# A change to a kernel

A Trainium2 kernel in raw Bass. Each change is traced through the code before it is run; then its result is given, and at the end why.

## The inputs

From the reference program:

~~~python
kernel_name = 'mk_dlrm_tower_d1_rec_r8_55f27a'
~~~

The reference program's inputs, by name, type and shape:

~~~text
r_dense_proj: float32 [2048, 128]
ids: int32 [2048, 26]
tbl_0: float32 [1000, 128]
tbl_1: float32 [1000, 128]
tbl_2: float32 [12500, 128]
tbl_3: float32 [1000, 128]
tbl_4: float32 [1250, 128]
tbl_5: float32 [125000, 128]
tbl_6: float32 [1250, 128]
tbl_7: float32 [12500, 128]
tbl_8: float32 [1000, 128]
tbl_9: float32 [1250, 128]
tbl_10: float32 [12500, 128]
tbl_11: float32 [1000, 128]
tbl_12: float32 [12500, 128]
tbl_13: float32 [1000, 128]
tbl_14: float32 [1250, 128]
tbl_15: float32 [1000, 128]
tbl_16: float32 [1250, 128]
tbl_17: float32 [12500, 128]
tbl_18: float32 [1000, 128]
tbl_19: float32 [12500, 128]
tbl_20: float32 [1000, 128]
tbl_21: float32 [1250, 128]
tbl_22: float32 [12500, 128]
tbl_23: float32 [1250, 128]
tbl_24: float32 [1000, 128]
tbl_25: float32 [1000, 128]
W_top1: float32 [607, 512]
b_top1: float32 [512]
W_top2: float32 [512, 256]
b_top2: float32 [256]
W_top3: float32 [256, 1]
~~~

## The kernel

This version passes the check below.

~~~python
from contextlib import ExitStack
import numpy as np
import concourse.bass as bass
from concourse import mybir
F32 = mybir.dt.float32
F32R = mybir.dt.float32r
I32 = mybir.dt.int32
ACT = mybir.ActivationFunctionType
ALU = mybir.AluOpType
P = 128
D = 128
TABLES = 26
VECS = TABLES + 1
LOOKUPS = 8
LOOK_ROWS = 1000
LOOK_K = 125
LOOK_CH = LOOK_ROWS // LOOK_K
UNIT_CH = LOOK_CH // 2
LOAD_K = LOOK_K // 16 * 16
RAWS = 4
SLOTS = 4
GATHERS = TABLES - LOOKUPS
ROWS = 1 + GATHERS
ROW = 28
HALF = ROW // 2
FOLD = HALF - 1
QUAD = 32
PAIRS = VECS * (VECS - 1) // 2
CHUNKS = 3
CHUNK = PAIRS // CHUNKS
GROUP = 4
GROUPS = -(-ROWS // GROUP)
DVE_GROUPS = (2,)
ACT_GROUPS = (0, 1, 3, 4)
PARTS = LOOKUPS // 2
GRAM_PARTS = tuple(QUAD * n // PARTS for n in range(PARTS + 1))
H1, H2 = 512, 256
def pair_rows(fields):
    vector = [0] + [1 + f for f in fields]
    rows = []
    for i in range(FOLD):
        for p in range(VECS):
            a, b = (p, i + HALF) if p < i + HALF else (i, p - FOLD)
            a, b = sorted((vector[a], vector[b]))
            rows.append(a * VECS - a * (a + 1) // 2 + b - a - 1)
    return np.array(rows)
def build(nc, dense, ids, look_ids, tables, look_tables, w1_dense, w1_pairs, b1, w2, b2, w3,
          fold_mask, identity, row_numbers, out):
    batch = dense.shape[0]
    tiles = batch // P
    pairs = tiles // 2
    assert tiles % 2 == 0 and pairs >= 3 and len(tables) == GATHERS and GROUPS == 5
    PAIR = 2 * P
    with ExitStack() as ctx:
        def sb(name, shape, dt=F32):
            return ctx.enter_context(nc.sbuf_tensor(name, shape, dt))
        def psum(name, shape):
            return ctx.enter_context(nc.psum_tensor(name, shape, F32))
        def sem(name):
            return ctx.enter_context(nc.semaphore(name))
        ids_sb = [sb(f"ids{j}", [P, GATHERS], I32) for j in range(2)]
        vecs = [sb(f"vecs{j}", [P, ROWS, D]) for j in range(2)]
        vecs_T = [sb(f"vecs_T{j}", [D, P, ROW]) for j in range(2)]
        raw = [sb(f"raw{k}", [P, LOOK_CH * D]) for k in range(RAWS)]
        look_hi = sb("look_hi", [LOOK_K, LOOKUPS, LOOK_CH, D], F32R)
        look_lo = sb("look_lo", [LOOK_K, LOOKUPS, LOOK_CH, D], F32R)
        assert LOOKUPS % 2 == 0 and LOOKUPS % SLOTS == 0
        STEP_IDS = LOOKUPS // 2
        step_ids = [sb(f"step_ids{a}", [P, STEP_IDS, PAIR], I32) for a in range(2)]
        onehot = sb("onehot", [LOOK_K, SLOTS, UNIT_CH, PAIR], F32R)
        looked = sb("looked", [D, LOOKUPS, PAIR])
        row_no = sb("row_no", [P, LOOK_CH])
        gram_rows = sb("gram_rows", [P, 2, FOLD, QUAD])
        pair_rows_sb = sb("pair_rows_sb", [P, PAIRS])
        block_ip = pair_rows_sb[:, :].rearrange("p (i m) -> p i m", i=FOLD)
        dense_T = sb("dense_T", [D, PAIR])
        pairs_T = sb("pairs_T", [P, CHUNKS, PAIR])
        h1_T = sb("h1_T", [P, H1 // P, PAIR])
        h2_T = raw[0][:, 0:H2 // P * PAIR].rearrange("p (c b) -> p c b", c=H2 // P)
        y_row = raw[1][0:1, 0:PAIR]
        w1_sb = sb("w1_sb", [P, 1 + CHUNKS, H1])
        w2_sb = sb("w2_sb", [P, H1 // P, H2])
        b2_sb = sb("b2_sb", [P, H2 // P])
        w3_sb = sb("w3_sb", [P, H2 // P])
        ident = sb("ident", [P, P])
        mask = sb("mask", [P, FOLD, FOLD], I32)
        vec_dve = psum("vec_dve", [P, GROUP, P])
        vec_act = [psum(f"vec_act{j}", [P, GROUP, P]) for j in range(2)]
        gram = psum("gram", [P, QUAD, QUAD])
        small = psum("small", [P, 512])
        hid1 = psum("hid1", [P, 2, PAIR])
        look_bank = psum("look_ps", [D, 512])
        look_ps = [look_bank[:, 0:PAIR], vec_dve[:, :, :].rearrange("p v b -> p (v b)")[:, 0:PAIR]]
        pairs_ps = small[:, 0:CHUNKS * P].rearrange("p (c b) -> p c b", c=CHUNKS)
        hid2 = small[:, :].rearrange("p (c b) -> p c b", c=H2 // P)
        y_ps = small[0:1, 0:PAIR]
        hid1_bank = hid1[:, :, :].rearrange("p o b -> p (o b)")
        pairs_end = [bank[:, 0:CHUNKS * P].rearrange("p (c b) -> p c b", c=CHUNKS) for bank in (look_bank, hid1_bank)]
        gram_banks = gram[:, :, :].rearrange("p g n -> p (g n)")
        vec_banks = [bank[:, :, :].rearrange("p v b -> p (v b)") for bank in (*vec_act, vec_dve)]
        hid1_end = [look_bank[:, 0:PAIR], gram_banks[:, 0:PAIR], gram_banks[:, 512:512 + PAIR], vec_banks[0][:, 0:PAIR]]
        hid2_end = [small[:, 0:PAIR], vec_banks[1][:, 0:PAIR]]
        y_end = vec_banks[2][0:1, 0:PAIR]
        def raw_table(f):
            return raw[f % RAWS][0:LOOK_K, :].rearrange("p (c d) -> p c d", c=LOOK_CH)
        w1_dense_raw = raw[0][:, 0:2 * H1].rearrange("p (c n) -> p c n", c=2)
        ids_in = [sem(f"ids_in{j}") for j in range(2)]
        dense_in = [sem(f"dense_in{j}") for j in range(2)]
        gathered = [sem(f"gathered{j}") for j in range(2)]
        gathered_end = [sem(f"gathered_end{q}") for q in range(GROUPS)]
        step_ids_in = [sem(f"step_ids_in{a}") for a in range(2)]
        table_in = [sem(f"table_in{n}") for n in range(LOOKUPS)]
        table_high, table_split = sem("table_high"), sem("table_split")
        w1_dense_in = sem("w1_dense_in")
        onehot_made, onehot_used, looked_up, merged = sem("onehot_made"), sem("onehot_used"), sem("looked_up"), sem("merged")
        gather_begun, fold_begun = sem("gather_begun"), sem("fold_begun")
        half_gram = sem("half_gram")
        ident_in, weights_in, mask_in, row_no_in = sem("ident_in"), sem("weights_in"), sem("mask_in"), sem("row_no_in")
        dve_set, w1d_summed = sem("dve_set"), sem("w1d_summed")
        turned_dve, turned_act = sem("turned_dve"), sem("turned_act")
        copied_dve, copied_act = sem("copied_dve"), sem("copied_act")
        dense_copied = sem("dense_copied")
        gram_ready, gram_turned = sem("gram_ready"), sem("gram_turned")
        half_turned, half_copied, folded = sem("half_turned"), sem("half_copied"), sem("folded")
        pairs_ready, pairs_copied = sem("pairs_ready"), sem("pairs_copied")
        h1_ready, h1_copied = sem("h1_ready"), sem("h1_copied")
        h2_ready, h2_copied = sem("h2_ready"), sem("h2_copied")
        y_ready, y_copied, y_out = sem("y_ready"), sem("y_copied"), sem("y_out")
        def at(n):
            return bass.ds(n * P, P)
        def positive(n):
            return not isinstance(n, int) or n > 0
        FIRST_TURN = 4
        def units(a):
            return [(i, (a * LOOKUPS + i) // 2, (a * LOOKUPS + i) % 2) for i in range(LOOKUPS)]
        with nc.Block() as block:
            @block.sync
            def _(sp):
                def load_ids(t, j, n):
                    if positive(n):
                        sp.wait_ge(gathered[j], 16 * GATHERS * n)
                    sp.dma_start(ids_sb[j][:, :], ids[at(t), :]).then_inc(ids_in[j], 16)
                def load_dense(t, j):
                    if positive(t - 1):
                        sp.wait_ge(turned_act, len(ACT_GROUPS) * (t - 1))
                    sp.dma_start(vecs[j][:, 0, :], dense[at(t), :]).then_inc(dense_in[j], 16)
                def load_step(s, a, pair):
                    if positive(s - 1):
                        sp.wait_ge(onehot_made, LOOKUPS * (s - 1))
                    first = a * LOOKUPS // 2
                    src = look_ids[first:first + STEP_IDS, bass.ds(pair * PAIR, PAIR)]
                    sp.dma_start(step_ids[a][:, :, :],
                                 src.unsqueeze(0).broadcast_to([P, STEP_IDS, PAIR])).then_inc(step_ids_in[a], 16)
                def load_table(f):
                    if f >= RAWS:
                        sp.wait_ge(table_split, f - RAWS + 1)
                    src = look_tables[f].rearrange("(p c) d -> p c d", c=LOOK_CH)
                    for rows in (slice(0, LOAD_K), slice(LOAD_K, LOOK_K)):
                        sp.dma_start(raw_table(f)[rows], src[rows]).then_inc(table_in[f], 16)
                def load_weight(dst, src):
                    sp.dma_start(dst, src).then_inc(weights_in, 16)
                load_ids(0, 0, 0)
                sp.dma_start(row_no[:, :], row_numbers).then_inc(row_no_in, 16)
                load_step(0, 0, 0)
                load_table(0)
                load_ids(1, 1, 0)
                sp.dma_start(ident[:, :], identity).then_inc(ident_in, 16)
                load_table(1)
                load_dense(0, 0)
                load_table(2)
                load_step(1, 1, 0)
                load_dense(1, 1)
                load_table(3)
                sp.dma_start(mask[:, :, :].rearrange("p i q -> p (i q)"), fold_mask).then_inc(mask_in, 16)
                load_weight(b2_sb[:, :], b2)
                load_weight(w3_sb[:, :], w3)
                for f in range(4, LOOKUPS):
                    load_table(f)
                load_step(2, 0, 1)
                load_ids(2, 0, 1)
                load_weight(w1_sb[0:CHUNK, 1:3, :], w1_pairs[0:2 * CHUNK, :].rearrange("(c k) n -> k c n", k=CHUNK))
                load_weight(w1_sb[0:CHUNK, 3, :], w1_pairs[2 * CHUNK:3 * CHUNK, :])
                load_weight(w1_sb[CHUNK:CHUNK + 1, 3, :], b1)
                load_step(3, 1, 1)
                load_dense(2, 0)
                load_ids(3, 1, 1)
                load_weight(w2_sb[:, :, :], w2.rearrange("(c k) n -> k c n", k=P))
                sp.wait_ge(table_split, RAWS + 1)
                sp.dma_start(w1_dense_raw, w1_dense.rearrange("(c k) n -> k c n", k=D)).then_inc(w1_dense_in, 16)
                load_dense(3, 1)
                with sp.Fori(2, pairs) as r:
                    load_step(2 * r, 0, r)
                    load_ids(2 * r, 0, r)
                    load_step(2 * r + 1, 1, r)
                    load_dense(2 * r, 0)
                    load_ids(2 * r + 1, 1, r)
                    load_dense(2 * r + 1, 1)
                sp.wait_ge(y_out, 16 * (pairs + 1))
            @block.gpsimd
            def _(pool):
                def gather(t, j, n, by_group=False):
                    if positive(t - 1):
                        pool.wait_ge(turned_act, len(ACT_GROUPS) * (t - 1))
                    pool.wait_ge(ids_in[j], 16 * n)
                    pool.sem_inc(gather_begun, 1)
                    for k in range(GATHERS):
                        if k == GATHERS // 2 and positive(t - 1):
                            pool.wait_ge(half_gram, t - 1)
                            pool.sem_inc(gather_begun, 1)
                        nc.gpsimd.indirect_dma_start(
                            out=vecs[j][:, 1 + k, :], out_offset=None, in_=tables[k],
                            in_offset=bass.IndirectOffsetOnAxis(ap=ids_sb[j][:, k:k + 1], axis=0),
                        ).then_inc(gathered_end[(1 + k) // GROUP] if by_group else gathered[j], 16)
                gather(0, 0, 1)
                gather(1, 1, 1)
                with pool.Fori(1, pairs - 1) as r:
                    gather(2 * r, 0, r + 1)
                    gather(2 * r + 1, 1, r + 1)
                gather(tiles - 2, 0, pairs)
                gather(tiles - 1, 1, pairs, by_group=True)
            @block.tensor
            def _(pe):
                def turn_group(t, j, q, looked_before):
                    if q in DVE_GROUPS:
                        n = len(DVE_GROUPS) * t + DVE_GROUPS.index(q)
                        bank, ready, copied, free = vec_dve, turned_dve, copied_dve, n
                        pe.wait_ge(looked_up, looked_before)
                    else:
                        k = ACT_GROUPS.index(q)
                        n = len(ACT_GROUPS) * t + k
                        bank, ready, copied, free = vec_act[k % 2], turned_act, copied_act, n - 1
                    if positive(free):
                        pe.wait_ge(copied, free)
                    for v in range(q * GROUP, min(ROWS, (q + 1) * GROUP)):
                        last = nc.tensor.transpose(bank[:, v - q * GROUP, :], vecs[j][:, v, :], ident[:, :])
                    last.then_inc(ready, 1)
                def look_up(s, a, pair, i, turned=0):
                    _, f, half = units(a)[i]
                    bank = look_ps[f % 2]
                    if isinstance(pair, int) and pair == 0 and half == 0:
                        pe.wait_ge(table_split, f + 1)
                    pe.wait_ge(onehot_made, LOOKUPS * s + i + 1)
                    if half == 0 and positive(LOOKUPS * pair + f - 1):
                        pe.wait_ge(looked_up, LOOKUPS * pair + f - 1)
                    if half == 0 and f % 2 == 1 and positive(turned):
                        pe.wait_ge(copied_dve, len(DVE_GROUPS) * turned)
                    for c in range(UNIT_CH):
                        ch = half * UNIT_CH + c
                        nc.tensor.matmul(bank, look_hi[:, f, ch, :], onehot[:, i % SLOTS, c, :],
                                         start=ch == 0, stop=False)
                        last = nc.tensor.matmul(bank, look_lo[:, f, ch, :], onehot[:, i % SLOTS, c, :],
                                                start=False, stop=ch == LOOK_CH - 1)
                    last.then_inc(onehot_used, 1)
                def pairs_out(t, bank=pairs_ps):
                    pe.wait_ge(folded, t + 1)
                    if positive(t):
                        pe.wait_ge(pairs_copied, t)
                    for c in range(CHUNKS):
                        last = nc.tensor.transpose(
                            bank[0:CHUNK, c, :],
                            pair_rows_sb[:, c * CHUNK:(c + 1) * CHUNK], ident[:, :])
                    last.then_inc(pairs_ready, 1)
                def layer1_operands(o):
                    cols = slice(o * P, (o + 1) * P)
                    operands = [(w1_sb[:, 0, cols], dense_T[:, :])]
                    for c in range(CHUNKS):
                        k = CHUNK + (c == CHUNKS - 1)
                        operands.append((w1_sb[0:k, 1 + c, cols], pairs_T[0:k, c, :]))
                    return operands
                def layer2_operand(o, c):
                    return w2_sb[:, c, o * P:(o + 1) * P], h1_T[:, c, :]
                def layer1(m, half):
                    if half == 0:
                        pe.wait_ge(pairs_copied, 2 * m + 2)
                        pe.wait_ge(dense_copied, 2 * m + 2)
                    if half == 1:
                        pe.wait_ge(h1_copied, 2 * m + 1)
                    for o in range(2):
                        for c, operand in enumerate(layer1_operands(2 * half + o)):
                            last = nc.tensor.matmul(hid1[:, o, :], *operand, start=c == 0, stop=c == CHUNKS)
                    last.then_inc(h1_ready, 1)
                def layer2_begin(m, t):
                    pe.wait_ge(h1_copied, 2 * m + 1)
                    pe.wait_ge(pairs_copied, t)
                    for c in range(H1 // P // 2):
                        nc.tensor.matmul(hid2[:, 0, :], *layer2_operand(0, c), start=c == 0, stop=False)
                def layer2_end(m):
                    pe.wait_ge(h1_copied, 2 * m + 2)
                    for o in range(H2 // P):
                        for c in range(H1 // P // 2 if o == 0 else 0, H1 // P):
                            last = nc.tensor.matmul(hid2[:, o, :], *layer2_operand(o, c),
                                                 start=c == 0, stop=c == H1 // P - 1)
                    last.then_inc(h2_ready, 1)
                def layer2(m, t):
                    layer2_begin(m, t)
                    layer2_end(m)
                def layer3(m):
                    pe.wait_ge(h2_copied, m + 1)
                    for c in range(H2 // P):
                        last = nc.tensor.matmul(y_ps, w3_sb[:, c:c + 1], h2_T[:, c, :],
                                                start=c == 0, stop=c == H2 // P - 1)
                    last.then_inc(y_ready, 1)
                def gram_part(j, part):
                    for g in range(GRAM_PARTS[part], GRAM_PARTS[part + 1]):
                        for s in range(P // QUAD):
                            v = vecs_T[j][:, s * QUAD + g, :]
                            last = nc.tensor.matmul(
                                gram[s * QUAD:s * QUAD + VECS, g, 0:2 * FOLD], v[:, 0:VECS],
                                v.rearrange("d (h n) -> d h n", h=2)[:, :, 0:FOLD], start=True, stop=True)
                    return last
                def turn_rows(t, j, pair, looked_before):
                    pe.wait_ge(dense_in[j], 16 * (pair + 1))
                    pe.wait_ge(gathered[j], 16 * GATHERS * (pair + 1))
                    for q in range(GROUPS):
                        turn_group(t, j, q, looked_before)
                def wait_for_vecs(t):
                    pe.wait_ge(copied_dve, len(DVE_GROUPS) * (t + 1))
                    pe.wait_ge(copied_act, len(ACT_GROUPS) * (t + 1))
                    pe.wait_ge(merged, t + 1)
                    if positive(t):
                        pe.wait_ge(gram_turned, t)
                def tile(t, j, pair, first=False, mlp=True, look=True):
                    def unit(i):
                        if look:
                            look_up(t + 2, j, pair + 1, i, t + 1)
                    if not first:
                        ahead = LOOKUPS // 2 * (t + 2) if look else LOOKUPS * pairs
                        turn_rows(t, j, pair, ahead)
                        pairs_out(t - 1)
                    if not look:
                        wait_for_vecs(t)
                        for part in range(PARTS):
                            last = gram_part(j, part)
                        last.then_inc(gram_ready, 1)
                        layer1(pair - 1, 0)
                        return
                    for i in range(4):
                        unit(i)
                    if mlp and j == 0:
                        layer1(pair - 1, 0)
                    if mlp and j == 1:
                        layer2(pair - 1, t)
                    wait_for_vecs(t)
                    for part in range(PARTS // 2):
                        last = gram_part(j, part)
                    last.then_inc(half_gram, 1)
                    unit(4)
                    unit(5)
                    if mlp and j == 0:
                        layer1(pair - 1, 1)
                    if mlp and j == 1:
                        layer3(pair - 1)
                    unit(6)
                    unit(7)
                    for part in range(PARTS // 2, PARTS):
                        last = gram_part(j, part)
                    last.then_inc(gram_ready, 1)
                pe.wait_ge(ident_in, 16)
                pe.wait_ge(dve_set, 3)
                for i in range(LOOKUPS):
                    if i == FIRST_TURN:
                        turn_rows(0, 0, 0, FIRST_TURN // 2)
                    look_up(0, 0, 0, i, 1 if i >= FIRST_TURN else 0)
                for i in range(LOOKUPS):
                    look_up(1, 1, 0, i, 1)
                tile(0, 0, 0, first=True, mlp=False)
                tile(1, 1, 0, mlp=False)
                pe.wait_ge(w1d_summed, 1)
                pe.wait_ge(weights_in, 6 * 16)
                with pe.Fori(1, pairs - 1) as r:
                    tile(2 * r, 0, r)
                    tile(2 * r + 1, 1, r)
                tile(tiles - 2, 0, pairs - 1, look=False)
                last = tiles - 1
                pe.wait_ge(dense_in[1], 16 * pairs)
                for q in range(GROUPS):
                    if q == 3:
                        pairs_out(last - 1, bank=pairs_end[0])
                        layer1(pairs - 2, 1)
                    first, end = max(1, q * GROUP), min(ROWS, (q + 1) * GROUP)
                    pe.wait_ge(gathered_end[q], 16 * (end - first))
                    turn_group(last, 1, q, LOOKUPS * pairs)
                layer2_begin(pairs - 2, last - 1)
                wait_for_vecs(last)
                for part in range(PARTS):
                    end = gram_part(1, part)
                end.then_inc(gram_ready, 1)
                layer2_end(pairs - 2)
                pairs_out(last, bank=pairs_end[1])
                pe.wait_ge(dense_copied, tiles)
                pe.wait_ge(gram_turned, tiles)
                pe.wait_ge(pairs_copied, last)
                end_ops = [layer1_operands(o) for o in range(H1 // P)]
                for o in range(H1 // P):
                    nc.tensor.matmul(hid1_end[o], *end_ops[o][0], start=True, stop=False)
                layer3(pairs - 2)
                pe.wait_ge(pairs_copied, tiles)
                for o in range(H1 // P):
                    for c in range(1, 1 + CHUNKS):
                        end = nc.tensor.matmul(hid1_end[o], *end_ops[o][c], start=False, stop=c == CHUNKS)
                    end.then_inc(h1_ready, 1)
                pe.wait_ge(y_copied, pairs - 1)
                for c, o in ((0, 0), (0, 1), (1, 0), (1, 1), (2, 0), (3, 0), (2, 1), (3, 1)):
                    if o == 0:
                        pe.wait_ge(h1_copied, 2 * (pairs - 1) + c + 1)
                    end = nc.tensor.matmul(hid2_end[o], *layer2_operand(o, c), start=c == 0, stop=c == H1 // P - 1)
                    if c == H1 // P - 1:
                        end.then_inc(h2_ready, 1)
                for c in range(H2 // P):
                    pe.wait_ge(h2_copied, pairs - 1 + c + 1)
                    end = nc.tensor.matmul(y_end, w3_sb[:, c:c + 1], h2_T[:, c, :],
                                           start=c == 0, stop=c == H2 // P - 1)
                end.then_inc(y_ready, 1)
            def copy_group(engine_copy, bank, j, q):
                lo, hi = q * GROUP, min(ROWS, (q + 1) * GROUP)
                return engine_copy(vecs_T[j][:, :, lo:hi].rearrange("d b v -> d v b"), bank[:, 0:hi - lo, :])
            @block.vector
            def _(dve):
                def turn(t):
                    dve.wait_ge(gram_ready, t + 1)
                    nc.vector.transpose(gram_rows[:, :, :, :].rearrange("p h n m -> p (h n m)"),
                                        gram[:, :, 0:2 * FOLD].rearrange("p g n -> p n g")).then_inc(gram_turned, 1)
                    dve.wait_ge(gram_turned, t + 1)
                    if positive(t):
                        dve.wait_ge(pairs_ready, t)
                    nc.vector.tensor_copy(block_ip, gram_rows[:, 1, :, 0:VECS]).then_inc(half_copied, 1)
                    dve.wait_ge(half_copied, t + 1)
                    dve.sem_inc(fold_begun, 1)
                    nc.vector.copy_predicated(block_ip[:, :, HALF:VECS], mask[:, :, :],
                                              gram_rows[:, 0, :, 1:HALF]).then_inc(folded, 1)
                def copy(t, j, k):
                    dve.wait_ge(turned_dve, len(DVE_GROUPS) * t + k + 1)
                    copy_group(nc.vector.tensor_copy, vec_dve, j, DVE_GROUPS[k]).then_inc(copied_dve, 1)
                def make_unit(s, a, i, f, half):
                    if positive(LOOKUPS * s + i + 1 - SLOTS):
                        dve.wait_ge(onehot_used, LOOKUPS * s + i + 1 - SLOTS)
                    for c in range(UNIT_CH):
                        ch = half * UNIT_CH + c
                        last = nc.vector.tensor_scalar(
                            onehot[:, i % SLOTS, c, :], step_ids[a][0:LOOK_K, f - a * LOOKUPS // 2, :],
                            row_no[0:LOOK_K, ch:ch + 1], None, ALU.is_equal)
                    last.then_inc(onehot_made, 1)
                def take_low(f):
                    dve.wait_ge(table_high, f + 1)
                    nc.vector.tensor_tensor(look_lo[:, f, :, :], raw_table(f), look_hi[:, f, :, :].bitcast(F32),
                                            ALU.subtract).then_inc(table_split, 1)
                def tile(t, j, pair, first=False, look=True):
                    made = units(j)
                    def unit(i):
                        if look:
                            make_unit(t + 2, j, *made[i])
                    if look:
                        dve.wait_ge(step_ids_in[j], 16 * (pair + 2))
                    for i in range(3):
                        unit(i)
                    if not first:
                        turn(t - 1)
                        copy(t, j, 0)
                    for i in range(3, LOOKUPS):
                        unit(i)
                nc.vector.memset(gram[:, 0:16, :], 0.0).then_inc(dve_set, 1)
                nc.vector.memset(gram[:, 16:32, :], 0.0).then_inc(dve_set, 1)
                nc.vector.memset(pairs_T[96:P, CHUNKS - 1, :], 1.0).then_inc(dve_set, 1)
                dve.wait_ge(row_no_in, 16)
                for s in range(2):
                    dve.wait_ge(step_ids_in[s], 16)
                    for i, f, half in units(s):
                        if s == 0 and i == FIRST_TURN + 2:
                            copy(0, 0, 0)
                        make_unit(s, s, i, f, half)
                        if half == 1:
                            take_low(f)
                tile(0, 0, 0, first=True)
                dve.wait_ge(w1_dense_in, 16)
                nc.vector.tensor_tensor(w1_sb[:, 0, :], w1_dense_raw[:, 0, :], w1_dense_raw[:, 1, :],
                                        ALU.add).then_inc(w1d_summed, 1)
                dve.wait_ge(mask_in, 16)
                tile(1, 1, 0)
                with dve.Fori(1, pairs - 1) as r:
                    tile(2 * r, 0, r)
                    tile(2 * r + 1, 1, r)
                tile(tiles - 2, 0, pairs - 1, look=False)
                last = tiles - 1
                turn(last - 1)
                copy(last, 1, 0)
                def turn_half(h):
                    return nc.vector.transpose(gram_rows[:, h, :, :].rearrange("p n m -> p (n m)"),
                                               gram[:, :, h * FOLD:(h + 1) * FOLD].rearrange("p g n -> p n g"))
                dve.wait_ge(gram_ready, tiles)
                turn_half(1).then_inc(half_turned, 1)
                turn_half(0).then_inc(gram_turned, 1)
                dve.wait_ge(gram_turned, tiles)
                dve.wait_ge(half_copied, tiles)
                dve.sem_inc(fold_begun, 1)
                nc.vector.copy_predicated(block_ip[:, :, HALF:VECS], mask[:, :, :],
                                          gram_rows[:, 0, :, 1:HALF]).then_inc(folded, 1)
            @block.scalar
            def _(act):
                def copy(t, j, k):
                    bank = vec_act[k % 2]
                    act.wait_ge(turned_act, len(ACT_GROUPS) * t + k + 1)
                    if k == 0 and positive(t - 1):
                        act.wait_ge(dense_copied, t - 1)
                    copy_group(nc.scalar.copy, bank, j, ACT_GROUPS[k]).then_inc(copied_act, 1)
                def copy_dense(t, j, copied):
                    act.wait_ge(copied_act, copied)
                    nc.scalar.copy(dense_T[:, j * P:(j + 1) * P], vecs_T[j][:, :, 0]).then_inc(dense_copied, 1)
                def copy_pairs(t, j, bank=pairs_ps):
                    act.wait_ge(pairs_ready, t + 1)
                    nc.scalar.copy(pairs_T[0:CHUNK, :, j * P:(j + 1) * P], bank[0:CHUNK, :, :]).then_inc(pairs_copied, 1)
                def relu1(m, half):
                    act.wait_ge(h1_ready, 2 * m + half + 1)
                    nc.scalar.activation(h1_T[:, 2 * half:2 * half + 2, :], hid1[:, :, :], ACT.Relu).then_inc(h1_copied, 1)
                def relu2(m):
                    act.wait_ge(h2_ready, m + 1)
                    nc.scalar.activation(h2_T[:, 0, :], hid2[:, 0, :], ACT.Relu, bias=b2_sb[:, 0:1])
                    nc.scalar.activation(h2_T[:, 1, :], hid2[:, 1, :], ACT.Relu,
                                         bias=b2_sb[:, 1:2]).then_inc(h2_copied, 1)
                def result(m, bank=y_ps):
                    act.wait_ge(y_ready, m + 1)
                    act.wait_ge(y_out, 16 * (m + 1))
                    nc.scalar.copy(y_row, bank).then_inc(y_copied, 1)
                    act.wait_ge(y_copied, m + 1)
                    act.dma_start(out[0:1, bass.ds(m * PAIR, PAIR)], y_row).then_inc(y_out, 16)
                def take_looked(s, a, pair, i):
                    _, f, half = units(a)[i]
                    if half == 1:
                        if f == 0 and positive(pair):
                            act.wait_ge(merged, 2 * pair)
                        act.wait_ge(onehot_used, LOOKUPS * s + i + 1)
                        nc.scalar.copy(looked[:, f, :], look_ps[f % 2]).then_inc(looked_up, 1)
                def merge(t, j, pair):
                    act.wait_ge(looked_up, LOOKUPS * (pair + 1))
                    nc.scalar.copy(vecs_T[j][:, :, ROWS:VECS].rearrange("d b v -> d v b"),
                                   looked[:, :, j * P:(j + 1) * P]).then_inc(merged, 1)
                def copies(t, j):
                    for k in range(len(ACT_GROUPS)):
                        copy(t, j, k)
                def dense_pair(pair):
                    copy_dense(2 * pair, 0, len(ACT_GROUPS) * 2 * pair + 1)
                    copy_dense(2 * pair + 1, 1, len(ACT_GROUPS) * (2 * pair + 1) + 1)
                def tile(t, j, pair, first=False, mlp=True, look=True):
                    def unit(i):
                        if look:
                            take_looked(t + 2, j, pair + 1, i)
                    if j == 0:
                        merge(t, 0, pair)
                    if not first:
                        copies(t, j)
                        copy_pairs(t - 1, 1 - j)
                    if j == 0:
                        merge(t + 1, 1, pair)
                    else:
                        dense_pair(pair)
                    for i in range(4):
                        unit(i)
                    if mlp and j == 0:
                        relu1(pair - 1, 0)
                    if mlp and j == 1:
                        relu2(pair - 1)
                    unit(4)
                    unit(5)
                    if mlp and j == 0 and look:
                        relu1(pair - 1, 1)
                    if mlp and j == 1:
                        result(pair - 1)
                    unit(6)
                    unit(7)
                def take_high(f):
                    act.wait_ge(table_in[f], 2 * 16)
                    nc.scalar.copy(look_hi[:, f, :, :], raw_table(f)).then_inc(table_high, 1)
                act.sem_inc(y_out, 16)
                ahead = LOOKUPS // 2
                for k in range(ahead):
                    take_high(k)
                for s in range(2):
                    for i, f, half in units(s):
                        if s == 0 and i == FIRST_TURN:
                            copies(0, 0)
                        take_looked(s, s, 0, i)
                        if half == 1 and f + ahead < LOOKUPS:
                            take_high(f + ahead)
                tile(0, 0, 0, first=True, mlp=False)
                act.wait_ge(dve_set, 3)
                act.wait_ge(weights_in, 6 * 16)
                tile(1, 1, 0, mlp=False)
                with act.Fori(1, pairs - 1) as r:
                    tile(2 * r, 0, r)
                    tile(2 * r + 1, 1, r)
                tile(tiles - 2, 0, pairs - 1, look=False)
                last = tiles - 1
                copy(last, 1, 0)
                copy(last, 1, 1)
                relu1(pairs - 2, 1)
                copy(last, 1, 2)
                copy(last, 1, 3)
                copy_pairs(last - 1, 0, pairs_end[0])
                dense_pair(pairs - 1)
                act.wait_ge(half_turned, 1)
                act.wait_ge(pairs_ready, last)
                nc.scalar.copy(block_ip, gram_rows[:, 1, :, 0:VECS]).then_inc(half_copied, 1)
                relu2(pairs - 2)
                copy_pairs(last, 1, pairs_end[1])
                result(pairs - 2)
                for o in range(H1 // P):
                    act.wait_ge(h1_ready, 2 * (pairs - 1) + o + 1)
                    nc.scalar.activation(h1_T[:, o, :], hid1_end[o], ACT.Relu).then_inc(h1_copied, 1)
                for o in range(H2 // P):
                    act.wait_ge(h2_ready, pairs - 1 + o + 1)
                    nc.scalar.activation(h2_T[:, o, :], hid2_end[o], ACT.Relu, bias=b2_sb[:, o:o + 1]).then_inc(h2_copied, 1)
                result(pairs - 1, y_end)
def kernel(**inputs):
    import concourse.bacc as bacc
    from concourse.bass_utils import run_bass_kernel_spmd
    nc = bacc.Bacc("TRN2", target_bir_lowering=False, num_devices=1)
    w1 = np.asarray(inputs["W_top1"])
    dense = np.ascontiguousarray(inputs["r_dense_proj"])
    ids = np.asarray(inputs["ids"])
    small = [f for f in range(TABLES) if inputs[f"tbl_{f}"].shape[0] == LOOK_ROWS][:LOOKUPS]
    large = [f for f in range(TABLES) if f not in small]
    arrays = {
        "dense": dense,
        "ids": np.ascontiguousarray(ids[:, large]),
        "look_ids": np.ascontiguousarray(ids[:, small].T),
        "w1_dense": np.ascontiguousarray(np.concatenate([w1[0:D], w1[D + PAIRS:]], axis=0)),
        "w1_pairs": np.ascontiguousarray(w1[D:D + PAIRS][pair_rows(large + small)]),
        "b1": np.ascontiguousarray(np.asarray(inputs["b_top1"]).reshape(1, H1)),
        "w2": np.ascontiguousarray(inputs["W_top2"]),
        "b2": np.ascontiguousarray(np.asarray(inputs["b_top2"]).reshape(H2 // P, P).T),
        "w3": np.ascontiguousarray(np.asarray(inputs["W_top3"]).reshape(H2 // P, P).T),
        "fold_mask": np.ascontiguousarray(np.broadcast_to(
            np.triu(np.ones((FOLD, FOLD), np.int32)).reshape(1, -1), (P, FOLD * FOLD))),
        "identity": np.eye(P, dtype=np.float32),
        "row_numbers": np.arange(P * LOOK_CH, dtype=np.float32).reshape(P, LOOK_CH),
    }
    for f in range(TABLES):
        arrays[f"tbl_{f}"] = np.ascontiguousarray(inputs[f"tbl_{f}"])
    ap = {name: nc.dram_tensor(name, a.shape, mybir.dt.from_np(a.dtype), kind="ExternalInput").ap()
          for name, a in arrays.items()}
    out = nc.dram_tensor("y", (1, dense.shape[0]), F32, kind="ExternalOutput").ap()
    build(nc, ap["dense"], ap["ids"], ap["look_ids"], [ap[f"tbl_{f}"] for f in large],
          [ap[f"tbl_{f}"] for f in small], ap["w1_dense"], ap["w1_pairs"], ap["b1"], ap["w2"], ap["b2"],
          ap["w3"], ap["fold_mask"], ap["identity"], ap["row_numbers"], out)
    r = run_bass_kernel_spmd(nc, [arrays], core_ids=[0])
    return r.results[0]["y"].reshape(dense.shape[0], 1)
~~~

## The check

Each version is built for the chip and then run in the instruction-level simulator with its race detector on. The run must end, and the outputs must be finite and agree with the reference within bounds. A version can fail by a data race, a semaphore race, a deadlock, NaN or inf, wrong values, a read of memory that it has not written, or a refusal by the build. The simulator fills memory that was never written with NaN and refuses most reads of bytes that still belong to an earlier tile.

## Change 1, to the kernel above

~~~diff
--- before.py
+++ after.py
@@ -11,14 +11,15 @@
 D = 128
 TABLES = 26
 VECS = TABLES + 1
-LOOKUPS = 8
+LOOKUPS = 10
 LOOK_ROWS = 1000
 LOOK_K = 125
 LOOK_CH = LOOK_ROWS // LOOK_K
 UNIT_CH = LOOK_CH // 2
 LOAD_K = LOOK_K // 16 * 16
-RAWS = 4
-SLOTS = 4
+RAWS = 3
+SLOTS = 5
+HALF_UNITS = LOOKUPS // 2
 GATHERS = TABLES - LOOKUPS
 ROWS = 1 + GATHERS
 ROW = 28
@@ -103,7 +104,7 @@
         y_end = vec_banks[2][0:1, 0:PAIR]
         def raw_table(f):
             return raw[f % RAWS][0:LOOK_K, :].rearrange("p (c d) -> p c d", c=LOOK_CH)
-        w1_dense_raw = raw[0][:, 0:2 * H1].rearrange("p (c n) -> p c n", c=2)
+        w1_dense_raw = raw[LOOKUPS % RAWS][:, 0:2 * H1].rearrange("p (c n) -> p c n", c=2)
         ids_in = [sem(f"ids_in{j}") for j in range(2)]
         dense_in = [sem(f"dense_in{j}") for j in range(2)]
         gathered = [sem(f"gathered{j}") for j in range(2)]
@@ -185,7 +186,7 @@
                 load_dense(2, 0)
                 load_ids(3, 1, 1)
                 load_weight(w2_sb[:, :, :], w2.rearrange("(c k) n -> k c n", k=P))
-                sp.wait_ge(table_split, RAWS + 1)
+                sp.wait_ge(table_split, LOOKUPS - RAWS + 1)
                 sp.dma_start(w1_dense_raw, w1_dense.rearrange("(c k) n -> k c n", k=D)).then_inc(w1_dense_in, 16)
                 load_dense(3, 1)
                 with sp.Fori(2, pairs) as r:
@@ -334,7 +335,7 @@
                         last.then_inc(gram_ready, 1)
                         layer1(pair - 1, 0)
                         return
-                    for i in range(4):
+                    for i in range(HALF_UNITS):
                         unit(i)
                     if mlp and j == 0:
                         layer1(pair - 1, 0)
@@ -344,14 +345,14 @@
                     for part in range(PARTS // 2):
                         last = gram_part(j, part)
                     last.then_inc(half_gram, 1)
-                    unit(4)
-                    unit(5)
+                    for i in range(HALF_UNITS, HALF_UNITS + 2):
+                        unit(i)
                     if mlp and j == 0:
                         layer1(pair - 1, 1)
                     if mlp and j == 1:
                         layer3(pair - 1)
-                    unit(6)
-                    unit(7)
+                    for i in range(HALF_UNITS + 2, LOOKUPS):
+                        unit(i)
                     for part in range(PARTS // 2, PARTS):
                         last = gram_part(j, part)
                     last.then_inc(gram_ready, 1)
@@ -552,20 +553,20 @@
                         merge(t + 1, 1, pair)
                     else:
                         dense_pair(pair)
-                    for i in range(4):
+                    for i in range(HALF_UNITS):
                         unit(i)
                     if mlp and j == 0:
                         relu1(pair - 1, 0)
                     if mlp and j == 1:
                         relu2(pair - 1)
-                    unit(4)
-                    unit(5)
+                    for i in range(HALF_UNITS, HALF_UNITS + 2):
+                        unit(i)
                     if mlp and j == 0 and look:
                         relu1(pair - 1, 1)
                     if mlp and j == 1:
                         result(pair - 1)
-                    unit(6)
-                    unit(7)
+                    for i in range(HALF_UNITS + 2, LOOKUPS):
+                        unit(i)
                 def take_high(f):
                     act.wait_ge(table_in[f], 2 * 16)
                     nc.scalar.copy(look_hi[:, f, :, :], raw_table(f)).then_inc(table_high, 1)
~~~

### Trace

1. The diff, in order.
   - Constants: `LOOKUPS` 8→10, `RAWS` 4→3, `SLOTS` 4→5, new `HALF_UNITS` = 5. Derived: `GATHERS` 16, `ROWS` 17, `GROUPS` 5, `PARTS` 5, `STEP_IDS` 5.
   - `w1_dense_raw` moves from `raw[0]` to `raw[LOOKUPS % RAWS]` = `raw[1]`.
   - SP waits for `table_split` 8 (was 5) before loading it.
   - PE `tile`: units split 5/2/3 instead of 4/2/2, around layer1/layer2, gram and layer3.
   - ACT `tile`: the same 5/2/3 split around relu1, relu2 and result.

2. Shapes and asserts. 10%2 = 0 and 10%5 = 0. ceil(17/4) = 5, so `GROUPS == 5` holds. Group 4 holds only row 16. `ROWS:VECS` is 17:27, ten columns, matching `looked`. `GRAM_PARTS` = (0, 6, 12, 19, 25, 32) covers all 32 g values, two parts before `half_gram` and three after. In the host code, `large + small` gives 16 + 10, matching the vector order. The inputs list eleven tables with 1000 rows, so `[:LOOKUPS]` takes ten; a shorter list would trip `len(tables) == GATHERS`.

3. Does SBUF hold it? Bytes per partition: ids 128, vecs 17408, vecs_T 28672, raw 12288, look_hi and look_lo 81920, step_ids 10240, onehot 20480, looked 10240; together 181376. The rest: row_no 32, gram_rows 3328, pair_rows_sb 1404, dense_T 1024, pairs_T 3072, h1_T 4096, w1 8192, w2 4096, b2 and w3 16, ident 512, mask 676; together 26448. The total is 207824. replaced That leaves about 5,000, and small per-tensor padding over some 25 tensors stays below it. PSUM declarations are unchanged.

4. `raw` reuse. Table f takes `raw[f % 3]`; its predecessor is f-3, and `sp.wait_ge(table_split, f - RAWS + 1)` waits for f-2 splits, that is, tables 0..f-3. `take_low` waits `table_high`, so the ACT read is covered too. `raw[1]` holds tables 1, 4, 7; table 7 is released at split 8, and `LOOKUPS - RAWS + 1` = 8. Width 2*H1 = 1024 fits `LOOK_CH*D` = 1024.

5. Does `y_row`, also in `raw[1]`, now collide with `w1_dense_raw`? `result(0)` writes it after `y_ready`, and PE passes `pe.wait_ge(w1d_summed, 1)` before any layer3. The DVE read is therefore finished. `h2_T` in `raw[0]` follows table 9: PE waited `table_split` 10 at f=9, long before h2_ready. No overlap is left unordered.

6. Can the startup deadlock with only three raw buffers? ACT runs `take_high(0..4)` before any `take_looked`.
   - Table 3 needs split 1: DVE makes units 0, 1 (no `onehot_used` wait for i<5), then `take_low(0)`. Step ids 0 and row_no are queued before table 3.
   - Table 4 needs split 2: units 2, 3, `take_low(1)`. Again no wait on PE.
   - ACT i=1: looked_up 1, then `take_high(5)` needs split 3. DVE unit 5 needs onehot_used 1, which PE's unit 0 supplies; `take_low(2)` follows.
   - ACT i=3: looked_up 2, then `take_high(6)` needs split 4, after DVE unit 7.

7. DVE first meets `copy(0, 0, 0)` at i=6, waiting turned_dve 1. PE at i=4 runs `turn_rows(0,0,0,2)`: q=0 and q=1 need no copy; q=2 needs looked_up 2, already given before ACT blocks on table 6. So turned_dve reaches 1. DVE units 6 and 7 need used 2 and 3, while PE has given 4. Split 4 arrives, ACT gets table 6 and then runs `copies(0, 0)`, which frees PE at q=3 (copied_act 1). Dense 0 and its ids were issued before table 3, so the turn's inputs arrive.

8. The rest of startup: `take_high(7)` needs split 5, DVE unit 9 needs used 5 (PE unit 4). `take_high(8)` needs split 6, DVE step 1 unit 1 needs used 7. PE unit 6 waits looked_up 2 and copied_dve 1, both given. `take_high(9)` needs split 7, step 1 unit 3 needs used 9; PE unit 8 waits looked_up 3, given by ACT i=5. Every wait has a supplier that does not depend on the waiter.

9. SP afterwards: `load_step(2)` waits made 10, `load_step(3)` waits 20, both from the DVE startup. The split-8 wait is reached after those, when step 1 has already delivered ten splits. `weights_in` still gets six increments. No cycle through ACT's weight wait.

10. One-hot ring: unit n = 10s+i, slot i%5 = n%5. The wait `LOOKUPS * s + i + 1 - SLOTS` covers unit n-5, the slot's prior user.

11. Does table-to-bank parity survive five tables per step? Step a=1 starts at `(10+0)//2` = 5, half 0. f runs 0..9 and the next pair begins at 0: banks alternate globally. `looked_up >= 10*pair+f-1` covers the table two back. In an odd tile the first unit is f=5, in `vec_dve`; it waits copied_dve t+1. DVE makes units 0..2 using slots of the earlier step, folds t-1, then copies t, none of it needing PE's unit 0. `turn_group` q=2 waits 5(t+2), every earlier look-up. Tile 1 waits 15, which ACT has after tile 0.

12. The 5/2/3 split now leaves a look-up half done at unit 4: f=2 in `look_bank` for j=0, f=7 in `vec_dve` for j=1. Could the intervening matmuls clear its bits? The Trainium skill's PSUM page states that a starting matmul clears its own bank's bits on the quadrants written. layer1 targets `hid1`, layer2 `small`, gram its two banks; no transpose into `vec_dve` falls there. Unit 5 has `start=False` because ch starts at 4, and the sum continues.

13. PE against ACT in a middle tile: units 0..4 give looks at 1 and 3; relu1 half 0 or relu2 matches layer1 or layer2. Unit 5 has no looked wait; unit 6 (third index 3) needs the look from unit 1; unit 8 needs unit 3's; the stated threshold for f=4 is tables 0..2, copied at unit 5. relu1 half 1 after unit 6 matches PE's layer1 half 1. `merged` t+1 is given at an even tile's start, and for an odd tile in the tile before it.

14. Last tiles: `gathered_end` counts are 3, 4, 4, 4, 1, equal to `end - first`. `half_gram` totals tiles-2, exactly the last gather's t-1. `look=False` keeps relu1 half 0 only, with half 1 in the epilogue. `vecs` overwrite still waits the q=4 transpose, issued last on PE.

15. Weighing: no race, cycle or stale read appears. The riskiest new access is the w1 dense DMA into `raw[1]`, closed by `sp.wait_ge(table_split, LOOKUPS - RAWS + 1)`; next is the open accumulation across gram, closed by separate banks. Remaining doubt lies in the 5 KiB SBUF margin. The forecast is a pass.

Verdict before the run: it passes the check (chance of passing: 86 in 100).

### Result

The version passed the check. It also gave the right result on a Trainium2 chip.

## Why change 1 passed

A near version failed with a data race:

~~~text
RaceCondition: Single-core race (core 0)
WRITE(raw0) without proper synchronization with prior op READ(raw0) which is DVE instruction #94, but this WRITE is only synchronized with DVE instructions through #93. The current op is SDMA packets on HWDGE queue of SP (qSPDynamicHW) engines 0,1,2,3,4,5,6,7,8,9,10,11,12,13,14,15 (#40 on engine 0).
Prior Instruction I-2416 : DVE TensorTensor wait:S[table_high]>=10 out=[dt.float32r@look_lo_set+9216:[[10240, 125], [1, 1024]]] in=[dt.float32@raw0_set:[[1024, 125], [1, 1024]], dt.float32@look_hi_set+9216:[[10240, 125], [1, 1024]]] op=AluOpType.subtract  update:S[table_split]++1
[cut]
~~~

From that version to this one:

~~~diff
--- before.py
+++ after.py
@@ -105,5 +105,5 @@
         def raw_table(f):
             return raw[f % RAWS][0:LOOK_K, :].rearrange("p (c d) -> p c d", c=LOOK_CH)
-        w1_dense_raw = raw[0][:, 0:2 * H1].rearrange("p (c n) -> p c n", c=2)
+        w1_dense_raw = raw[LOOKUPS % RAWS][:, 0:2 * H1].rearrange("p (c n) -> p c n", c=2)
         ids_in = [sem(f"ids_in{j}") for j in range(2)]
         dense_in = [sem(f"dense_in{j}") for j in range(2)]
@@ -187,5 +187,5 @@
                 load_ids(3, 1, 1)
                 load_weight(w2_sb[:, :, :], w2.rearrange("(c k) n -> k c n", k=P))
-                sp.wait_ge(table_split, RAWS + 1)
+                sp.wait_ge(table_split, LOOKUPS - RAWS + 1)
                 sp.dma_start(w1_dense_raw, w1_dense.rearrange("(c k) n -> k c n", k=D)).then_inc(w1_dense_in, 16)
                 load_dense(3, 1)
~~~

The easiest place to break is the DMA of `w1_dense` into a table buffer. With ten tables and `RAWS` = 3, `raw[0]` holds tables 0, 3, 6, 9 and `raw[1]` holds 1, 4, 7.

The near version kept `raw[0]` with `sp.wait_ge(table_split, RAWS + 1)`, which is 4. The message names I-2416, a subtract into `look_lo_set+9216`, waiting `table_high` >= 10. Since 9216 = 9 * 1024, it is `take_low(9)`. The DMA was ordered only through DVE #93, one instruction short of it. That bound likely comes from `load_step(3, 1, 1)`, which waits `onehot_made` 20; `take_low(9)` follows that increment.

In this version the target is `raw[LOOKUPS % RAWS]` = `raw[1]`, last read by `take_low(7)`. The wait `LOOKUPS - RAWS + 1` = 8 names exactly that split, and `take_low` waits for `table_high`, so the ACT read is covered too. The buffer move does the real work: with `raw[0]`, a wait of 8 would still miss table 9, while with `raw[1]`, the earlier wait for 20 units already implies nine splits (neither mix run).

The rule comes from the code: the wait must count the last reader of the reused buffer, or already imply it. The original met it with tables 0 and 4 in `raw[0]` and a wait of 5.

The trace in hindsight. The forecast was right. Step 4 decided it: table 7 is the last in `raw[1]` and split 8 frees it.

Step 9 is false: "step 1 has already delivered ten splits". `onehot_made` 20 comes before `take_low(9)`, so nine are assured; that gap is the near version's race.

Step 13 is false: "needs the look from unit 1". Unit 6 has f = 3 and waits for two looks, the second copied at unit 3. Its "unit 8 needs unit 3's" is corrected in the same sentence to unit 5. Step 12 left out unit 6, also half done across layer1 or layer3; those write `hid1` and `small`, so it is safe.

The result settles the SBUF margin.

To carry over. When the number of items or ring buffers changes, recompute which item last uses any buffer that is later reused, and check that the wait before the overwrite counts that item's last reader or already implies it, not an earlier increment.
